# A change to a kernel

A Trainium2 kernel in raw Bass. Each change is traced through the code before it is run; then its result is given, and at the end why.

## The kernel

This version passes the check below. Parts that the changes do not touch are left out, as marked.

~~~python
from contextlib import ExitStack
import numpy as np
import concourse.bass as bass
from concourse import mybir
F32 = mybir.dt.float32
ALU = mybir.AluOpType
ACT = mybir.ActivationFunctionType
AX = mybir.AxisListType
P = 128
C = 2
H, DH = 16, 16
G = 8
NG = 32
NQ = 4
NC = 4
CLAMP = 256.0
EPS = 1e-8
SETUP = 11392
UNROLL = 6
PA_STYLE1, PA_STYLEK, PA_DEMOD1, PA_N = 0, 2, 4, 6
PB_STYLEO, PB_DEMODO, PB_ULAST, PB_U = 0, 2, 4, 5
def build(nc, xT, condT, from_cond, w3T, columns, dproj, uproj, kb, wdec, bdec, bdec_last, vmat, ident, outT):
    B, _, _, S = xT.shape
    D = C * P
    HID = uproj.shape[0]
    K = vmat.shape[0]
    CD = condT.shape[0]
    GAIN = float(np.float32(1.0) / np.sqrt(CD).astype(np.float32))
    SCALE = 1.0 / float(np.sqrt(DH))
    KP = HID // 2 + 2
    PB_N = PB_U + C * K
    NROW = 2 * HID + 2 * D + D
    R_DG, R_DB, R_UG, R_UB, R_DK = 0, HID, 2 * HID, 2 * HID + D, 2 * HID + 2 * D
    W = C * S
    assert W == 512 and S == 2 * P and D == H * DH
    with ExitStack() as ctx:
        def sb(name, shape, dt=F32):
            return ctx.enter_context(nc.sbuf_tensor(name, shape, dt))
        def psum(name):
            return ctx.enter_context(nc.psum_tensor(name, [P, W], F32))
        def sem(name):
            return ctx.enter_context(nc.semaphore(name))
        rows_dram = nc.dram_tensor("rows_dram", [B, NROW], F32).ap()
        v_dram = nc.dram_tensor("v_dram", [2, P, W], F32).ap()
        cond = sb("cond", [CD, B])
# ... lines 46 to 51 left out
        bds, bdl = sb("bds", [P, C, K]), sb("bdl", [P, 1])
        vms = sb("vms", [P, D])
        idn = sb("idn", [P, P])
        pa_all, pb_all = sb("pa_all", [P, B, PA_N]), sb("pb_all", [P, B, PB_N])
        bc = sb("bc", [P, 2, NROW])
        pa, pb = sb("pa", [P, PA_N]), sb("pb", [P, 2, PB_N])
        wd, wu = sb("wd", [P, C, HID]), sb("wu", [HID, D])
        w1, wk, wo = sb("w1", [P, C, D]), sb("wk", [P, 2, C, D]), sb("wo", [P, 2, C, D])
        xin = sb("xin", [P, 2, W])
        hid = sb("hid", [HID, S])
# ... lines 62 to 73 left out
        x3 = sb("x3", [P, 2, W])
        rr = sb("rr", [P, S])
        at = (D + 1) * K
        wds = su[:, 0:at]
# ... lines 78 to 80 left out
        rows = su[0:B, at:at + NROW]
        at += NROW
        rk0, rk1 = su[0:B, at:at + D], su[0:B, at + D:at + 2 * D]
        at += 2 * D
        def setup_columns(at, n):
            return su[:, at:at + n * C * B].rearrange("p (n c b) -> p n c b", n=n, c=C)
        sty, sty2 = setup_columns(at, 3), setup_columns(at + 3 * C * B, 3)
        at += 6 * C * B
        dem, dt1, dt2 = (setup_columns(at + 2 * C * B * n, 2) for n in range(3))
        assert at + 6 * C * B <= SETUP
        gbd, gbu = fcs[:, 3 * D:3 * D + 2 * HID], fcs[:, 3 * D + 2 * HID:]
        ps_h, ps_f, ps_1, ps_k = (psum(n) for n in ("ps_h", "ps_f", "ps_1", "ps_k"))
        ps_o = ps_k
        ps_g = ctx.enter_context(nc.psum_tensor("ps_g", [P, 4, W], F32))
        ps_s, ps_t, ps_a, ps_l = (ps_g[:, n, :] for n in range(4))
        LOW, LOWP = slice(HID, HID + K), slice(HID, HID + KP)
        ld_cond, ld_w3, ld_small = sem("ld_cond"), sem("ld_w3"), sem("ld_small")
        ld_gamma, ld_wdec = sem("ld_gamma"), [sem("ld_wdec0"), sem("ld_wdec1")]
        bc0_ready, bc1_ready = sem("bc0_ready"), sem("bc1_ready")
        rows_out = sem("rows_out")
        x_in = [sem("x_in0"), sem("x_in1")]
        bc_in = [sem("bc_in0"), sem("bc_in1")]
        out_st = [sem("out_st0"), sem("out_st1")]
        bk_in, bv_in, v_out = ([sem(n + "0"), sem(n + "1")] for n in ("bk_in", "bv_in", "v_out"))
        zero_m, zero_k, zero_v = sem("zero_m"), sem("zero_k"), sem("zero_v")
        su_pe, su_act, su_dve = sem("su_pe"), sem("su_act"), sem("su_dve")
        dec_done, dec_turned, dec_out = sem("dec_done"), sem("dec_turned"), sem("dec_out")
        pa_ready, pb_ready, w1_ready, wo_ready = sem("pa_ready"), sem("pb_ready"), sem("w1_ready"), sem("wo_ready")
        pb0_ready = sem("pb0_ready")
        wd_half, wu_half, wk_half = sem("wd_half"), sem("wu_half"), sem("wk_half")
        wd_ready, wu_ready, wk_ready = sem("wd_ready"), sem("wu_ready"), sem("wk_ready")
        down_done, up_done, l1_done, key_done = sem("down_done"), sem("up_done"), sem("l1_done"), sem("key_done")
        hid_ready, x1_ready, y1_ready, yc_ready, x2_ready = (
            sem("hid_ready"), sem("x1_ready"), sem("y1_ready"), sem("yc_ready"), sem("x2_ready"))
        kx_ready, ct_ready, km_ready, vt_ready = sem("kx_ready"), sem("ct_ready"), sem("km_ready"), sem("vt_ready")
        s_done, max_ready, sd_ready, ex_ready = sem("s_done"), sem("max_ready"), sem("sd_ready"), sem("ex_ready")
        sum_ready, inv_ready, pr_ready = sem("sum_ready"), sem("inv_ready"), sem("pr_ready")
        pt_ready, am_ready = sem("pt_ready"), sem("am_ready")
        av_done, on_ready, t_done, ot_ready = sem("av_done"), sem("on_ready"), sem("t_done"), sem("ot_ready")
        o_done, z_ready, x3_ready = sem("o_done"), sem("z_ready"), sem("x3_ready")
        o_half, x2o_ready, x3_half = sem("o_half"), sem("x2o_ready"), sem("x3_half")
        l3_half, xo_half = sem("l3_half"), sem("xo_half")
        r_done, rr_ready, l3_done, xo_ready = sem("r_done"), sem("rr_ready"), sem("l3_done"), sem("xo_ready")
        def after(eng, s, b, per=1):
            if isinstance(b, int) and b < 0:
                return
            eng.wait_ge(s, (b + 1) * per if per > 1 else b + 1)
        def pair_count(b, par):
            return (b - par) * 8 + 16
        def quarters_count(b, slot):
            return (b - slot) * (8 * NQ) + 16 * NQ
        N_SMALL = 7
        SU_STY, SU_STY2, SU_VARK, SU_ROWS, SU_VAR1, SU_DEMOD1, SU_PAIR, SU_VARO, SU_DEMODO, SU_LAST = 1, 2, 3, 7, 8, 13, 16, 17, 22, 23
        SA_SQK, SA_SQ, SA_ROOTK, SA_ROWS, SA_STY, SA_PA0, SA_ROOT1, SA_ROOTO = 1, 2, 3, 4, 5, 6, 7, 8
        SP_STY, SP_BC0, SP_VARK, SP_ROWS, SP_VAR1, SP_BC1, SP_DK, SP_VARO, SP_LAST = 1, 2, 3, 4, 5, 6, 7, 8, 9
        FIRST, LAST = 8, 26
        assert (LAST - FIRST) % UNROLL == 0 and LAST + 5 < B
        def has(b):
            return not isinstance(b, int) or 0 <= b < B
        def steps(eng, step):
            for i in range(-4, FIRST):
                step(i, i % UNROLL)
            with eng.Fori(FIRST, LAST - UNROLL + 1, UNROLL) as i:
                for j in range(UNROLL):
                    step(i + j, (FIRST + j) % UNROLL)
            for i in range(LAST, B - 3):
                step(i, i % UNROLL)
        block = ctx.enter_context(nc.Block())
        @block.sync
        def _(sp):
            sp.dma_start(cond[:, :], condT).then_inc(ld_cond, 16)
            sp.dma_start(fcs[:, 0:3 * D], from_cond[:, 0:3 * D]).then_inc(ld_cond, 16)
            sp.dma_start(cols[:, :, :], columns).then_inc(ld_cond, 16)
            sp.dma_start(w3s[:, :, :, :], w3T).then_inc(ld_w3, 16)
            small = [(dpj[:, :, :], dproj), (upj[:, :], uproj), (kbr[:, :], kb.to_broadcast([P, D])),
                     (bds[:, :, :], bdec), (bdl[LOW, :], bdec_last), (vms[LOW, :], vmat), (idn[:, :], ident)]
            assert len(small) == N_SMALL
            sp.wait_ge(zero_m, 1)
            for dst, src in small:
                sp.dma_start(dst, src).then_inc(ld_small, 16)
            sp.dma_start(xin[:, 0, :], xT[0].rearrange("p c s -> p (c s)")).then_inc(x_in[0], 16)
            sp.dma_start(xin[:, 1, :], xT[1].rearrange("p c s -> p (c s)")).then_inc(x_in[1], 16)
            sp.wait_ge(su_act, SA_ROWS)
            sp.dma_start(rows_dram[:, 0:R_DK], rows[:, 0:R_DK]).then_inc(rows_out, 16)
            sp.wait_ge(su_dve, SU_ROWS)
            sp.dma_start(rows_dram[:, R_DK:], rows[:, R_DK:]).then_inc(rows_out, 16)
            sp.wait_ge(rows_out, 32)
            def load(b, par):
                after(sp, x1_ready, b - 2)
                sp.dma_start(xin[:, par, :], xT[b].rearrange("p c s -> p (c s)")).then_inc(x_in[par], 16)
                if b >= 4:
                    after(sp, wk_ready, b - 2)
                after(sp, wd_ready, b - 2)
                after(sp, wu_ready, b - 2)
                sp.dma_start(bc[:, par, :], rows_dram[b:b + 1, :].to_broadcast([P, NROW])).then_inc(bc_in[par], 16)
            load(2, 0)
            load(3, 1)
            def keys_to_diagonal(b, slot):
                after(sp, ct_ready, b)
                after(sp, s_done, b - 2)
                for q in range(1 if b == B - 1 else 2):
                    for a in range(2):
                        part = slice(64 * q + a, 64 * q + 64, 2)
                        sp.dma_start(bk[part, slot, 2 * q + a, :], ct[part, :]).then_inc(bk_in[slot], 16)
            def values_out(b, slot):
                after(sp, vt_ready, b)
                if b >= 2:
                    sp.wait_ge(bv_in[slot], quarters_count(b - 2, slot))
                sp.dma_start(v_dram[slot], vt[:, slot, :]).then_inc(v_out[slot], 16)
            def values_to_diagonal(b, slot):
                sp.wait_ge(v_out[slot], pair_count(b, slot))
                after(sp, av_done, b - 2)
                by_quadrant = v_dram[slot].rearrange("(q r) (c f) -> c r q f", q=NQ, c=NC)
                for c in range(NC):
                    sp.dma_start(bv[32 * c:32 * c + 32, slot, c, :].rearrange("r (q f) -> r q f", q=NQ), by_quadrant[c]).then_inc(bv_in[slot], 16)
# ... lines 196 to 209 left out
            for c in range(C):
                sp.wait_ge(*((xo_half, 1) if c == 0 else (xo_ready, B)))
                sp.dma_start(outT[B - 1][:, c, :], xo[(B - 1) % 2][:, c * S:(c + 1) * S]).then_inc(out_st[(B - 1) % 2], 16)
            sp.wait_ge(out_st[0], 16 * B // 2)
            sp.wait_ge(out_st[1], 16 * B // 2 + 16)
        @block.tensor
        def _(pe):
            pe.wait_ge(ld_cond, 16 * 3)
            for n in range(3):
                for c in range(C):
                    mm = pe.matmul(ps_h[:, (n * C + c) * B:(n * C + c + 1) * B], afs[n][:, c * P:(c + 1) * P],
                                   cond[:, :], start=True, stop=True, skip_group_check=True)
            mm.then_inc(su_pe, 1)
            first, second = (cond[:, b:b + 1].to_broadcast([CD, P]) for b in range(2))
            pe.wait_ge(ld_gamma, 16)
            pe.matmul(ps_f[:, 0:2 * HID], first, gbd, start=True, stop=True)
            pe.matmul(ps_1[:, :], first, gbu, start=True, stop=True).then_inc(su_pe, 1)
            pe.wait_ge(su_act, SA_SQK)
            pe.wait_ge(su_dve, SU_STY2)
            for c in range(C):
                mm = pe.matmul(ps_g[0:B, 0, 0:D], sty2[:, 1, c, :], x3[:, 0, c * D:(c + 1) * D],
                               start=(c == 0), stop=(c == C - 1))
            mm.then_inc(su_pe, 1)
            pe.matmul(ps_g[0:B, 1, 0:2 * HID], cond[:, :], gbd, start=True, stop=True)
            pe.matmul(ps_g[0:B, 2, :], cond[:, :], gbu, start=True, stop=True).then_inc(su_pe, 1)
            pe.wait_ge(su_act, SA_SQ)
            pe.wait_ge(ld_small, 16 * N_SMALL)
            def second_scales():
                pe.wait_ge(su_act, SA_ROWS)
                pe.matmul(ps_g[:, 2, 0:2 * HID], second, gbd, start=True, stop=True)
                pe.matmul(ps_l, second, gbu, start=True, stop=True).then_inc(su_pe, 1)
            def first_key_demodulations():
                pe.wait_ge(su_dve, SU_ROWS)
                for b in range(2):
                    mm = pe.matmul(ps_g[:, 0, b * D:(b + 1) * D], idn[0:B, b:b + 1].to_broadcast([B, P]), rows[:, R_DK:R_DK + D],
                                   start=True, stop=True)
                mm.then_inc(su_pe, 1)
            def variances(out, n, sq):
                for o in range(C):
                    for c in range(C):
                        mm = pe.matmul(out[:, o * B:(o + 1) * B], sq[:, c * D + o * P:c * D + (o + 1) * P], sty2[:, n, c, :],
                                       start=(c == 0), stop=(c == C - 1), skip_group_check=True)
                mm.then_inc(su_pe, 1)
            def decoder(c):
                pe.wait_ge(ld_wdec[c], 16 * 4)
                after(pe, dec_turned, c - 1)
                of_half = wds[:, c * P * K:(c + 1) * P * K].rearrange("p (q h n) -> p q h n", q=4, h=2)
                for h in range(2):
                    for q in range(4):
                        mm = pe.matmul(ps_g[32 * q:32 * q + 32, 2 + h, 0:16 * K], cond[:, :],
                                       of_half[:, q, h, :], start=True, stop=True, skip_group_check=True)
                mm.then_inc(dec_done, 1)
            def decoder_last():
                pe.matmul(ps_h[LOW, 0:B], wds[:, D * K:(D + 1) * K], cond[:, :], start=True, stop=True,
                          skip_group_check=True).then_inc(su_pe, 1)
            def last_row(b):
                return min(b, B - 1) if isinstance(b, int) else b
            def down_and_l3_in(b, par, b3, slot):
                if has(b):
                    after(pe, wd_ready, b)
                    pe.wait_ge(x_in[par], pair_count(b, par))
                    after(pe, hid_ready, b - 1)
                last = isinstance(b3, int) and b3 >= B - 2
                if has(b3):
                    after(pe, pb_ready, b3)
                    if last:
                        pe.wait_ge(x3_half, b3 - (B - 3))
                    else:
                        after(pe, x3_ready, b3)
                    after(pe, rr_ready, b3 - 1)
                for c in range(C):
                    if last and c == 1:
                        after(pe, x3_ready, b3)
                    if has(b):
                        for n in range(HID // 32):
                            mm = pe.matmul(ps_h[32 * n:32 * n + 32, 0:S], wd[:, c, 32 * n:32 * n + 32], xin[:, par, c * S:(c + 1) * S],
                                           start=(c == 0), stop=(c == C - 1), skip_group_check=True)
                        if c == C - 1:
                            mm.then_inc(down_done, 1)
                    if has(b3):
                        mm = pe.matmul(ps_h[LOW, 0:S], pb[:, slot, PB_U + c * K:PB_U + (c + 1) * K], x3[:, slot, c * S:(c + 1) * S],
                                       start=(c == 0), stop=(c == C - 1), skip_group_check=True)
                        if c == C - 1:
                            mm.then_inc(r_done, 1)
            def up_and_l3_out(b, b3):
                if has(b):
                    after(pe, wu_ready, b)
                    after(pe, hid_ready, b)
                    after(pe, x1_ready, b - 1)
                if has(b3):
                    after(pe, rr_ready, b3)
                    after(pe, xo_ready, b3 - 1)
                for c in range(C):
                    if has(b):
                        mm = pe.matmul(ps_f[:, c * S:(c + 1) * S], wu[:, c * P:(c + 1) * P], hid[:, :],
                                       start=True, stop=True, skip_group_check=True)
                        if c == C - 1:
                            mm.then_inc(up_done, 1)
                    if has(b3):
                        last = isinstance(b3, int) and b3 == B - 1
                        if last and c == 1:
                            after(pe, ot_ready, b3)
                        mm = pe.matmul((ps_t if last and c == 1 else ps_l)[:, c * S:(c + 1) * S], vms[LOWP, c * P:(c + 1) * P], rr[LOWP, :],
                                       start=True, stop=True, skip_group_check=True)
                        if c == C - 1:
                            mm.then_inc(l3_done, 1)
                        elif isinstance(b3, int) and b3 == B - 1:
                            mm.then_inc(l3_half, 1)
            def l1(b):
                after(pe, w1_ready, b)
                after(pe, x1_ready, b)
                after(pe, y1_ready, b - 1)
                for o in range(C):
                    for c in range(C):
                        mm = pe.matmul(ps_1[:, o * S:(o + 1) * S], w1[:, c, o * P:(o + 1) * P],
                                       x1[:, c * S:(c + 1) * S], start=(c == 0), stop=(c == C - 1),
                                       skip_group_check=True)
                mm.then_inc(l1_done, 1)
# ... lines 328 to 358 left out
            def turn(b):
                after(pe, on_ready, b)
                after(pe, ot_ready, b - 1)
                for c in range(C):
                    for a in range(2):
                        mm = pe.transpose(ps_t[:, c * S + a * P:c * S + (a + 1) * P], on[:, a * D + c * P:a * D + (c + 1) * P], idn[:, :])
                mm.then_inc(t_done, 1)
# ... lines 366 to 390 left out
            def fill(i, j):
                down_and_l3_in(i + 4, j % 2, i - 2, j % 2)
                if i == -4:
                    variances(ps_k, 0, x2[:, 0, :])
                if i == -3:
                    pe.wait_ge(bc1_ready, 2)
                    variances(ps_t, 2, x2[:, 1, :])
                if i == -2:
                    decoder(0)
                if has(i + 1):
                    scores(i + 1, (j + 1) % 2)
                up_and_l3_out(i + 4, i - 2)
                if has(i + 3):
                    key(i + 3, (j + 3) % UNROLL, (j + 1) % 2)
                if i == -4:
                    second_scales()
                l1(i + 4)
                if i == -4:
                    first_key_demodulations()
            def step(i, j):
                late = i >= B - 3
                if i == B:
                    out_proj(i - 1, (j + 1) % 2)
                if i == 2:
                    pe.wait_ge(su_dve, SU_LAST)
                if has(i + 4) or has(i - 2):
                    down_and_l3_in(i + 4, j % 2, i - 2, j % 2)
                if has(i + 1):
                    scores(i + 1, (j + 1) % 2)
                if late and i < B - 1:
                    out_proj(i - 1, (j + 1) % 2)
                if late and has(i):
                    attend(i, j % 2)
                if i == B - 1:
                    out_proj(i - 1, (j + 1) % 2)
                if has(i + 4) or has(i - 2):
                    up_and_l3_out(i + 4, i - 2)
                if not late:
                    attend(i, j % 2)
                if has(i + 3):
                    key(i + 3, (j + 3) % UNROLL, (j + 1) % 2)
                if has(i):
                    turn(i)
                if has(i + 4):
                    l1(i + 4)
                if i < B - 4:
                    out_proj(i, j % 2)
                if i == 0:
                    after(pe, on_ready, 0)
                    decoder(1)
                    decoder_last()
# ... lines 442 to 445 left out
            def l3_in(b):
                down_and_l3_in(B, 0, b, b % 2)
            def l3_out(b):
                up_and_l3_out(B, b)
# ... lines 450 to 472 left out
        def _(act):
            def load_decoder(c):
                ends = [c * P * K + n * 32 * K for n in range(4)] + [P * K if c == 0 else (D + 1) * K]
                for at, end in zip(ends, ends[1:]):
                    act.dma_start(wds[:, at:end], wdec[:, at:end]).then_inc(ld_wdec[c], 16)
# ... lines 478 to 487 left out
            act.activation(rk1[:, :], rk0[:, :], ACT.Sqrt).then_inc(su_act, 1)
            act.wait_ge(su_pe, SP_ROWS)
            act.copy(rows[:, 0:2 * HID], ps_g[0:B, 1, 0:2 * HID])
            act.copy(rows[:, R_UG:R_UG + 2 * D], ps_g[0:B, 2, :]).then_inc(su_act, 1)
            def put_styles():
                act.wait_ge(su_dve, SU_STY)
                act.copy(pa_all[:, :, PA_STYLE1:PA_STYLE1 + 2].rearrange("p b c -> p c b"), sty[:, 0, :, :])
                act.copy(pa_all[:, :, PA_STYLEK:PA_STYLEK + 2].rearrange("p b c -> p c b"), sty[:, 1, :, :])
                act.copy(pb_all[:, :, PB_STYLEO:PB_STYLEO + 2].rearrange("p b c -> p c b"), sty[:, 2, :, :]).then_inc(su_act, 1)
                act.wait_ge(su_act, SA_STY)
                act.copy(pa[:, 0:PA_DEMOD1], pa_all[:, 0, 0:PA_DEMOD1]).then_inc(su_act, 1)
            def put_demodulation():
                act.wait_ge(su_dve, SU_DEMOD1)
                act.copy(pa[:, PA_DEMOD1:], pa_all[:, 0, PA_DEMOD1:]).then_inc(pa_ready, 1)
            def root(n, su):
                act.wait_ge(su_dve, su)
                act.activation(dt1[:, n, :, :], dem[:, n, :, :], ACT.Sqrt).then_inc(su_act, 1)
            def store(b, par):
                after(act, xo_ready, b)
                act.dma_start(outT[bass.ds(b, 1), :, :, :].rearrange("o p c s -> p (o c s)"), xo[par]).then_inc(out_st[par], 16)
            def mask_keys(b):
                if isinstance(b, int) and b == 0:
                    act.wait_ge(su_dve, SU_PAIR)
                after(act, ct_ready, b)
                after(act, s_done, b - 1)
                for x in range(2):
                    ins = act.activation(km[:, :].rearrange("p (u x h) -> p x u h", x=2, h=H)[:, x], ct[:, :].rearrange("p (u h) -> p u h", h=H), ACT.Copy, scale=odd[:, x:x + 1])
                ins.then_inc(km_ready, 1)
            def put_parameters(b):
                after(act, wk_ready, b - 1)
                after(act, y1_ready, b - 1)
                if isinstance(b, int) and b == 0:
                    act.wait_ge(su_act, SA_PA0)
                else:
                    act.copy(pa[:, :], pa_all[:, bass.ds(b, 1), :].rearrange("p o n -> p (o n)")).then_inc(pa_ready, 1)
            def make_w1(b):
                if not isinstance(b, int) or b > 0:
                    after(act, pa_ready, b)
                after(act, l1_done, b - 1)
                for c in range(C):
                    ins = act.activation(w1[:, c, :], w1s[:, c, :], ACT.Copy, scale=pa[:, PA_STYLE1 + c:PA_STYLE1 + c + 1])
                ins.then_inc(w1_ready, 1)
            def first_wo():
                act.wait_ge(su_act, SA_STY)
                act.copy(pb[:, 0, 0:PB_DEMODO], pb_all[:, 0, 0:PB_DEMODO]).then_inc(pb0_ready, 1)
                act.wait_ge(pb0_ready, 1)
                scale_wo(0)
            def first_demodulation():
                act.wait_ge(su_dve, SU_DEMODO)
                act.copy(pb[:, 0, PB_DEMODO:PB_ULAST], pb_all[:, 0, PB_DEMODO:PB_ULAST]).then_inc(pb0_ready, 1)
                act.wait_ge(pb0_ready, 2)
            def first_decoder():
                act.wait_ge(dec_out, 2)
                act.wait_ge(su_dve, SU_LAST)
                act.copy(pb[:, 0, PB_ULAST:], pb_all[:, 0, PB_ULAST:]).then_inc(pb_ready, 1)
            def make_wo(b, par):
                after(act, r_done, b - 2)
                after(act, rr_ready, b - 2)
                act.copy(pb[:, par, :], pb_all[:, bass.ds(b, 1), :].rearrange("p o n -> p (o n)")).then_inc(pb_ready, 1)
                after(act, pb_ready, b)
                after(act, o_done, b - 2)
                scale_wo(par)
            def scale_wo(par):
                for c in range(C):
                    ins = act.activation(wo[:, par, c, :], wos[:, c, :], ACT.Copy, scale=pb[:, par, PB_STYLEO + c:PB_STYLEO + c + 1])
                ins.then_inc(wo_ready, 1)
            def relu(b):
                after(act, down_done, b)
                after(act, up_done, b - 1)
                act.activation(hid[:, :], ps_h[0:HID, 0:S], ACT.Relu).then_inc(hid_ready, 1)
            def y(b):
                after(act, l1_done, b)
                after(act, pa_ready, b)
                after(act, yc_ready, b - 1)
                for c in range(C):
                    ins = act.activation(y1[:, c * S:(c + 1) * S], ps_1[:, c * S:(c + 1) * S], ACT.Identity,
                                         scale=pa[:, PA_DEMOD1 + c:PA_DEMOD1 + c + 1], bias=b1s[:, c:c + 1])
                ins.then_inc(y1_ready, 1)
            def mask_probs(b):
                after(act, pt_ready, b)
                after(act, av_done, b - 1)
                for x in range(2):
                    ins = act.activation(am[:, :].rearrange("p (u x h) -> p x u h", x=2, h=H)[:, x], pt[:, :].rearrange("p (u h) -> p u h", h=H), ACT.Copy, scale=pair[:, x:x + 1])
                ins.then_inc(am_ready, 1)
            def exp(b):
                after(act, sd_ready, b)
                after(act, pr_ready, b - 1)
                after(act, sum_ready, b - 1)
                act.activation(ex, sc, ACT.Exp, scale=SCALE).then_inc(ex_ready, 1)
            def take_turned(b):
                after(act, t_done, b)
                if isinstance(b, int) and b == B - 1:
                    after(act, ex_ready, b)
                else:
                    after(act, o_done, b - 1)
                act.copy(sc if isinstance(b, int) and b == B - 1 else ot, ps_t).then_inc(ot_ready, 1)
            def z(b, par):
                after(act, o_done, b)
                after(act, x3_ready, b - 1)
                for c in range(C):
                    ins = act.activation(zz[:, c * S:(c + 1) * S], ps_o[:, c * S:(c + 1) * S], ACT.Identity,
                                         scale=pb[:, par, PB_DEMODO + c:PB_DEMODO + c + 1], bias=obs[:, c:c + 1])
                ins.then_inc(z_ready, 1)
            def r(b, par):
                after(act, r_done, b)
                after(act, l3_done, b - 1)
                if isinstance(b, int) and b == 0:
                    act.wait_ge(zero_m, 3)
                act.activation(rr[LOW, :], ps_h[LOW, 0:S], ACT.Identity, bias=pb[LOW, par, PB_ULAST:PB_ULAST + 1]).then_inc(rr_ready, 1)
            def fill(i, j):
                relu(i + 4)
                if i == -4:
                    put_styles()
                put_parameters(i + 4)
                make_w1(i + 4)
                if i == -3:
                    root(1, SU_VARO)
                if i == -4:
                    load_decoder(1)
                    root(0, SU_VAR1)
                    act.wait_ge(su_pe, SP_BC1)
                    act.copy(bc[:, 1, 0:2 * HID], ps_g[:, 2, 0:2 * HID]).then_inc(bc1_ready, 1)
                    act.copy(bc[:, 1, R_UG:R_UG + 2 * D], ps_l).then_inc(bc1_ready, 1)
                    put_demodulation()
                if has(i + 1):
                    exp(i + 1)
                    mask_keys(i + 2)
                y(i + 4)
                if i == -3:
                    mask_keys(0)
            def step(i, j):
                if isinstance(i, int) and i < 0:
                    fill(i, j)
                    return
                if isinstance(i, int) and i == 1:
                    first_demodulation()
                late = isinstance(i, int) and i >= B - 3
                if isinstance(i, int) and i == B:
                    z(i - 1, (j + 1) % 2)
                if has(i + 4):
                    put_parameters(i + 4)
                    relu(i + 4)
                if isinstance(i, int) and i == 0:
                    mask_probs(0)
                if has(i - 1) and not late:
                    z(i - 1, (j + 1) % 2)
                if has(i + 4):
                    make_w1(i + 4)
                if has(i + 1):
                    exp(i + 1)
                if late and i < B:
                    z(i - 1, (j + 1) % 2)
                if has(i + 2):
                    mask_keys(i + 2)
                if isinstance(i, int) and i == 0:
                    first_wo()
                if isinstance(i, int) and i == 1:
                    first_decoder()
                if has(i) and not (isinstance(i, int) and i == 0):
                    make_wo(i, j % 2)
                if has(i):
                    take_turned(i)
                if has(i - 2):
                    store(i - 2, j % 2)
                if has(i + 4):
                    y(i + 4)
                if has(i + 1):
                    mask_probs(i + 1)
# ... lines 656 to 686 left out
            def make_x2(b, slot):
                after(pool, yc_ready, b)
                after(pool, x1_ready, b)
                after(pool, x3_ready, b - UNROLL)
                after(pool, key_done, b - UNROLL)
                pool.tensor_tensor(x2[:, slot, :], x1[:, :], yc[:, :], ALU.add).then_inc(x2_ready, 1)
            def decoder_bias(c):
                pool.wait_ge(dec_turned, c + 1)
                pool.wait_ge(ld_small, 16 * N_SMALL)
                dst = pb_all[:, :, PB_U + c * K:PB_U + (c + 1) * K]
                pool.tensor_tensor(dst, dst, bds[:, c, :].unsqueeze(1).to_broadcast([P, B, K]), ALU.add).then_inc(dec_out, 1)
            def probs(b):
                after(pool, inv_ready, b)
                after(pool, ex_ready, b)
                after(pool, pt_ready, b - 1)
                pool.tensor_tensor(pr.rearrange("p (u j) -> p u j", j=H), ex.rearrange("p (u j) -> p u j", j=H),
                                   sinv[:, :].unsqueeze(2).to_broadcast([P, NG, H]), ALU.mult).then_inc(pr_ready, 1)
            def make_x3(b, slot, par):
                after(pool, z_ready, b)
                after(pool, x2_ready, b)
                after(pool, xo_ready, b - 2)
                pool.tensor_tensor(x3[:, par, :], x2[:, slot, :], zz, ALU.add).then_inc(x3_ready, 1)
# ... lines 709 to 731 left out
            def scale_up(b, par):
                row = bc[:, par, :]
                if isinstance(b, int) and b == 1:
                    pool.wait_ge(bc1_ready, 2)
                after(pool, up_done, b - 1)
                pool.tensor_tensor(wu[:, :], upj[:, :], row[0:HID, R_UG:R_UG + D], ALU.mult).then_inc(wu_half, 1)
                after(pool, wu_half, b)
                pool.tensor_tensor(wu[:, :], wu[:, :], row[0:HID, R_UB:R_UB + D], ALU.add).then_inc(wu_ready, 1)
            def fill(i, j):
                scale_down(i + 5, (j + 1) % 2)
                scale_up(i + 5, (j + 1) % 2)
                if has(i + 1):
                    probs(i + 1)
                make_x2(i + 4, (j + 4) % UNROLL)
                if i == -1:
                    decoder_bias(0)
            def step(i, j):
                if isinstance(i, int) and i < 0:
                    fill(i, j)
                    return
                if has(i + 3) and not (isinstance(i, int) and i == 0):
                    make_x2(i + 3, (j + 3) % UNROLL)
                if has(i + 4):
                    make_wk(i + 4, j % 2)
                if isinstance(i, int) and i == 1:
                    decoder_bias(1)
                if has(i + 5):
                    scale_down(i + 5, (j + 1) % 2)
                if has(i + 1):
                    probs(i + 1)
                if has(i - 1):
                    make_x3(i - 1, (j - 1) % UNROLL, (j + 1) % 2)
                if has(i + 5):
                    scale_up(i + 5, (j + 1) % 2)
# ... lines 766 to 776 left out
        def _(dve):
            count = [0]
            def setup(ins):
                count[0] += 1
                ins.then_inc(su_dve, 1)
                dve.wait_ge(su_dve, count[0])
            dve.wait_ge(su_pe, SP_STY)
            dve.wait_ge(ld_cond, 16 * 3)
            styles = ps_h[:, 0:3 * C * B].rearrange("p (n c b) -> p n c b", n=3, c=C)
# ... lines 786 to 794 left out
            def newton(var, root, tmp, out):
                yield dve.reciprocal(tmp, root)
                yield dve.tensor_tensor(root, tmp, tmp, ALU.mult)
                yield dve.scalar_tensor_tensor(out=root, in0=root, scalar=-0.5, in1=var, op0=ALU.mult, op1=ALU.mult)
                yield dve.scalar_tensor_tensor(out=out, in0=root, scalar=1.5, in1=tmp, op0=ALU.add, op1=ALU.mult)
            dve.wait_ge(su_pe, SP_VARK)
            setup(dve.tensor_scalar(rk0[:, :], ps_g[0:B, 0, 0:D], EPS, None, ALU.add))
            assert count[0] == SU_VARK
# ... lines 803 to 806 left out
            def variances(n, ps, made):
                dve.wait_ge(su_pe, made)
                setup(dve.tensor_scalar(dem[:, n, :, :].rearrange("p c b -> p (c b)"), ps[:, 0:C * B], EPS, None, ALU.add))
            def demodulation(n, root, dst):
                dve.wait_ge(su_act, root)
                var, first, tmp = (t[:, n, :, :].rearrange("p c b -> p (c b)") for t in (dem, dt1, dt2))
                for ins in newton(var, first, tmp, var):
                    setup(ins)
                setup(dve.tensor_copy(dst.rearrange("p b c -> p c b"), dem[:, n, :, :]))
            def first_demodulation():
                variances(0, ps_k, SP_VAR1)
                assert count[0] == SU_VAR1
                demodulation(0, SA_ROOT1, pa_all[:, :, PA_DEMOD1:PA_DEMOD1 + 2])
                assert count[0] == SU_DEMOD1
            def output_variances():
                variances(1, ps_t, SP_VARO)
                assert count[0] == SU_VARO
            def output_demodulation():
                demodulation(1, SA_ROOTO, pb_all[:, :, PB_DEMODO:PB_DEMODO + 2])
                assert count[0] == SU_DEMODO
            def rows_of_pairs():
                dve.wait_ge(ld_small, 16 * N_SMALL)
                setup(dve.tensor_reduce(pair[:, :], idn[:, :].rearrange("p (m x) -> p x m", x=2), AX.X, ALU.max))
                setup(dve.tensor_reduce(odd2[:, :, :], idn[:, :].rearrange("p (q x e) -> p x q e", q=2, x=2), AX.X, ALU.max))
                setup(dve.tensor_reduce(odd[:, :], odd2[:, :, :], AX.X, ALU.max))
                assert count[0] == SU_PAIR
            def decoder_last():
                dve.wait_ge(zero_m, 2)
                dve.wait_ge(ld_small, 16 * N_SMALL)
                dve.wait_ge(su_pe, SP_LAST)
                setup(dve.tensor_scalar(pb_all[LOW, :, PB_ULAST], ps_h[LOW, 0:B], bdl[LOW, 0:1], None, ALU.add))
                assert count[0] == SU_LAST
            def turn_decoder(c):
                dve.wait_ge(zero_m, 2)
                dve.wait_ge(dec_done, c + 1)
                at = PB_U + c * K
                dve.transpose(pb_all[:, :, at:at + K].rearrange("p b k -> p k b"),
                              ps_g[:, 2:4, 0:16 * K].rearrange("p h (f k) -> p k h f", k=K)).then_inc(dec_turned, 1)
            def make_wk(b, par):
                after(dve, pa_ready, b)
                after(dve, key_done, b - 2)
                if b < 2:
                    dve.wait_ge(su_pe, SP_DK)
                    demod = ps_g[:, 0, b * D:(b + 1) * D]
                else:
                    dve.wait_ge(bc_in[par], pair_count(b - 2, par))
                    demod = bc[:, par, R_DK:R_DK + D]
                for c in range(C):
                    ins = dve.scalar_tensor_tensor(out=wk[:, par, c, :], in0=wks[:, c, :], scalar=pa[:, PA_STYLEK + c:PA_STYLEK + c + 1],
                                                   in1=demod, op0=ALU.mult, op1=ALU.mult)
                ins.then_inc(wk_ready, 1)
            def make_x1(b, par):
                after(dve, up_done, b)
                after(dve, l1_done, b - 1)
                after(dve, x2_ready, b - 1)
                dve.scalar_tensor_tensor(out=x1[:, :], in0=xin[:, par, :], scalar=2.0, in1=ps_f[:, :],
                                         op0=ALU.mult, op1=ALU.add).then_inc(x1_ready, 1)
            def clip(b):
                after(dve, y1_ready, b)
                after(dve, x2_ready, b - 1)
                dve.tensor_scalar(yc[:, :], y1[:, :], -CLAMP, CLAMP, ALU.max, ALU.min).then_inc(yc_ready, 1)
            def take_keys(b):
                after(dve, key_done, b)
                after(dve, ct_ready, b - 1)
                after(dve, vt_ready, b - 1)
                dve.tensor_tensor(kx[:, :].rearrange("p (a f) -> p a f", a=2), ps_k[:, :].rearrange("p (a f) -> p a f", a=2),
                                  kbr[:, :].unsqueeze(1).to_broadcast([P, 2, D]), ALU.add).then_inc(kx_ready, 1)
            def turn_keys(b, slot):
                after(dve, kx_ready, b)
                after(dve, km_ready, b - 1)
                if not isinstance(b, int) or b >= 1:
                    dve.wait_ge(bk_in[1 - slot], quarters_count(b - 1, 1 - slot))
                dve.transpose(ct[:, :].rearrange("p (u h) -> p h u", h=H),
                              kx[:, :].rearrange("p (a h d) -> p h d a", a=2, h=H)).then_inc(ct_ready, 1)
            def turn_values(b, slot):
                after(dve, kx_ready, b)
                if not isinstance(b, int) or b >= 2:
                    dve.wait_ge(v_out[slot], pair_count(b - 2, slot))
                dve.transpose(vt[:, slot, :].rearrange("p (u d) -> p d u", d=DH),
                              kx[:, :].rearrange("p (a j d) -> p d j a", a=2, j=H)).then_inc(vt_ready, 1)
            def softmax_max(b):
                after(dve, s_done, b)
                dve.tensor_reduce(smax[:, :], ps_s.rearrange("p (u j) -> p u j", j=H), AX.X, ALU.max).then_inc(max_ready, 1)
            def softmax_shift(b):
                after(dve, max_ready, b)
                after(dve, ex_ready, b - 1)
                dve.tensor_tensor(sc.rearrange("p (u j) -> p u j", j=H), ps_s.rearrange("p (u j) -> p u j", j=H),
                                  smax[:, :].unsqueeze(2).to_broadcast([P, NG, H]), ALU.subtract).then_inc(sd_ready, 1)
            def softmax_sum(b):
                after(dve, ex_ready, b)
                dve.tensor_reduce(ssum[:, :], ex.rearrange("p (u j) -> p u j", j=H), AX.X, ALU.add).then_inc(sum_ready, 1)
            def softmax_inverse(b):
                after(dve, sum_ready, b)
                after(dve, pr_ready, b - 1)
                dve.reciprocal(sinv[:, :], ssum[:, :]).then_inc(inv_ready, 1)
            def turn_probs(b):
                after(dve, pr_ready, b)
                after(dve, am_ready, b - 1)
                dve.transpose(pt[:, :].rearrange("p (v e) -> p v e", e=2 * H),
                              pr.rearrange("p (v a j) -> p v j a", a=2, j=H)).then_inc(pt_ready, 1)
            def turn_attended(b):
                after(dve, av_done, b)
                after(dve, t_done, b - 1)
                dve.transpose(on.rearrange("p (r h d) -> p d r h", r=2, h=H),
                              ps_a.rearrange("p (m c d) -> p d c m", c=NC, d=DH)).then_inc(on_ready, 1)
            def r(b, par):
                after(dve, r_done, b)
                after(dve, pb_ready, b)
                after(dve, l3_done, b - 1)
                if isinstance(b, int) and b == 0:
                    dve.wait_ge(zero_m, 3)
                dve.tensor_scalar(rr[LOW, :], ps_h[LOW, 0:S], pb[LOW, par, PB_ULAST:PB_ULAST + 1], None, ALU.add).then_inc(rr_ready, 1)
            def make_out(b, par):
                after(dve, l3_done, b)
                after(dve, x3_ready, b)
                if not isinstance(b, int) or b >= 2:
                    dve.wait_ge(out_st[par], (b - par) * 8)
                dve.tensor_tensor(xo[par], x3[:, par, :], ps_l, ALU.add).then_inc(xo_ready, 1)
            def fill(i, j):
                if i == -2:
                    turn_decoder(0)
                if has(i + 1):
                    softmax_max(i + 1)
                    softmax_shift(i + 1)
                make_x1(i + 4, j % 2)
                if i == -4:
                    first_demodulation()
                if has(i + 1):
                    softmax_sum(i + 1)
                    softmax_inverse(i + 1)
                if has(i + 1):
                    turn_probs(i + 1)
                make_wk(i + 4, j % 2)
                if has(i + 3):
                    take_keys(i + 3)
                if i == -1:
                    clip(i + 4)
                if has(i + 3):
                    turn_keys(i + 3, (j + 1) % 2)
                if i == -3:
                    output_demodulation()
                if i < -1:
                    clip(i + 4)
                if i == -4:
                    rows_of_pairs()
                    output_variances()
                if has(i + 3):
                    turn_values(i + 3, (j + 1) % 2)
            def step(i, j):
                if isinstance(i, int) and i < 0:
                    fill(i, j)
                    return
                if has(i + 3) and not (isinstance(i, int) and i == 0):
                    clip(i + 3)
                if isinstance(i, int) and i == 1:
                    turn_decoder(1)
                    decoder_last()
                if has(i - 2):
                    r(i - 2, j % 2)
                if has(i + 1):
                    softmax_max(i + 1)
                    softmax_shift(i + 1)
                if has(i + 4):
                    make_x1(i + 4, j % 2)
                if has(i):
                    turn_attended(i)
                if has(i + 1):
                    softmax_sum(i + 1)
                    softmax_inverse(i + 1)
                if has(i + 3):
                    take_keys(i + 3)
                if has(i - 2):
                    make_out(i - 2, j % 2)
                if has(i + 1):
                    turn_probs(i + 1)
                if has(i + 3):
                    turn_keys(i + 3, (j + 1) % 2)
                    turn_values(i + 3, (j + 1) % 2)
# ... lines 985 to 1000 left out
            def add_bias(b, x2o):
                after(dve, x2_ready, B - 1)
                after(dve, vt_ready, B - 1)
                for c in range(C):
                    ins = dve.tensor_scalar(x2o[:, halves[c]], x2[:, b % UNROLL, halves[c]], obs[:, c:c + 1], None, ALU.add)
                ins.then_inc(x2o_ready, 1)
# ... lines 1007 to 1033 left out
def kernel(x, cond_512, L0_cond_down_project, L0_cond_down_gamma, L0_cond_down_beta, L0_cond_up_project,
# ... lines 1035 to 1041 left out
    B, S, D = x.shape
    K = L3_cond_V.shape[0]
    def chunks(w):
        w = _np.asarray(w)
        return w.reshape(D // 128, 128, -1).transpose(1, 0, 2)
    def column(v):
        return _np.asarray(v).reshape(D // 128, 128).T
# ... lines 1049 to 1069 left out
    args = [nc.dram_tensor(n, a.shape, _mybir.dt.from_np(a.dtype), kind="ExternalInput").ap() for n, a in arrays.items()]
    args.append(nc.dram_tensor("outT", arrays["xT"].shape, _mybir.dt.float32, kind="ExternalOutput").ap())
# ... lines 1072 to 1076 left out
~~~

## The check

Each version is built for the chip and then run in the instruction-level simulator with its race detector on. The run must end, and the outputs must be finite and agree with the reference within bounds. A version can fail by a data race, a semaphore race, a deadlock, NaN or inf, wrong values, a read of memory that it has not written, or a refusal by the build. The simulator fills memory that was never written with NaN and refuses most reads of bytes that still belong to an earlier tile.

## Change 1, to the kernel above

~~~diff
--- before.py
+++ after.py
@@ -94,6 +94,8 @@
         ps_g = ctx.enter_context(nc.psum_tensor("ps_g", [P, 4, W], F32))
         ps_s, ps_t, ps_a, ps_l = (ps_g[:, n, :] for n in range(4))
         LOW, LOWP = slice(HID, HID + K), slice(HID, HID + KP)
+        LAST_Q = slice(HID + 32, HID + 32 + K)
+        TOP, BOTTOM = slice(0, HID), slice(HID, P)
         ld_cond, ld_w3, ld_small = sem("ld_cond"), sem("ld_w3"), sem("ld_small")
         ld_gamma, ld_wdec = sem("ld_gamma"), [sem("ld_wdec0"), sem("ld_wdec1")]
         bc0_ready, bc1_ready = sem("bc0_ready"), sem("bc1_ready")
@@ -129,7 +131,7 @@
             return (b - par) * 8 + 16
         def quarters_count(b, slot):
             return (b - slot) * (8 * NQ) + 16 * NQ
-        N_SMALL = 7
+        N_SMALL = 8
         SU_STY, SU_STY2, SU_VARK, SU_ROWS, SU_VAR1, SU_DEMOD1, SU_PAIR, SU_VARO, SU_DEMODO, SU_LAST = 1, 2, 3, 7, 8, 13, 16, 17, 22, 23
         SA_SQK, SA_SQ, SA_ROOTK, SA_ROWS, SA_STY, SA_PA0, SA_ROOT1, SA_ROOTO = 1, 2, 3, 4, 5, 6, 7, 8
         SP_STY, SP_BC0, SP_VARK, SP_ROWS, SP_VAR1, SP_BC1, SP_DK, SP_VARO, SP_LAST = 1, 2, 3, 4, 5, 6, 7, 8, 9
@@ -137,6 +139,10 @@
         assert (LAST - FIRST) % UNROLL == 0 and LAST + 5 < B
         def has(b):
             return not isinstance(b, int) or 0 <= b < B
+        def split(b):
+            if isinstance(b, int) and b < 6:
+                return S if b == 5 else P
+            return S - HID
         def steps(eng, step):
             for i in range(-4, FIRST):
                 step(i, i % UNROLL)
@@ -153,7 +159,7 @@
             sp.dma_start(cols[:, :, :], columns).then_inc(ld_cond, 16)
             sp.dma_start(w3s[:, :, :, :], w3T).then_inc(ld_w3, 16)
             small = [(dpj[:, :, :], dproj), (upj[:, :], uproj), (kbr[:, :], kb.to_broadcast([P, D])),
-                     (bds[:, :, :], bdec), (bdl[LOW, :], bdec_last), (vms[LOW, :], vmat), (idn[:, :], ident)]
+                     (bds[:, :, :], bdec), (bdl[LOW, :], bdec_last), (bdl[LAST_Q, :], bdec_last), (vms[LOW, :], vmat), (idn[:, :], ident)]
             assert len(small) == N_SMALL
             sp.wait_ge(zero_m, 1)
             for dst, src in small:
@@ -260,10 +266,25 @@
                                        of_half[:, q, h, :], start=True, stop=True, skip_group_check=True)
                 mm.then_inc(dec_done, 1)
             def decoder_last():
-                pe.matmul(ps_h[LOW, 0:B], wds[:, D * K:(D + 1) * K], cond[:, :], start=True, stop=True,
-                          skip_group_check=True).then_inc(su_pe, 1)
+                for rows in (LOW, LAST_Q):
+                    mm = pe.matmul(ps_h[rows, 0:B], wds[:, D * K:(D + 1) * K], cond[:, :], start=True, stop=True,
+                                   skip_group_check=True)
+                mm.then_inc(su_pe, 1)
             def last_row(b):
                 return min(b, B - 1) if isinstance(b, int) else b
+            def down_part(b, par, c, rows, tokens):
+                for n in range(HID // 32):
+                    mm = pe.matmul(ps_h[rows.start + 32 * n:rows.start + 32 * n + 32, tokens], wd[:, c, 32 * n:32 * n + 32],
+                                   xin[:, par, c * S + tokens.start:c * S + tokens.stop],
+                                   start=(c == 0), stop=(c == C - 1), skip_group_check=True)
+                return mm
+            def l3_part(b3, slot, c):
+                for n, rows in enumerate((LOW, LAST_Q)):
+                    mm = pe.matmul(ps_h[rows, 0:P], pb[:, slot, PB_U + c * K:PB_U + (c + 1) * K],
+                                   x3[:, slot, c * S + n * P:c * S + (n + 1) * P],
+                                   start=(c == 0), stop=(c == C - 1), skip_group_check=True)
+                if c == C - 1:
+                    mm.then_inc(r_done, 1)
             def down_and_l3_in(b, par, b3, slot):
                 if has(b):
                     after(pe, wd_ready, b)
@@ -277,20 +298,20 @@
                     else:
                         after(pe, x3_ready, b3)
                     after(pe, rr_ready, b3 - 1)
+                at = split(b)
+                if has(b):
+                    down_part(b, par, 0, TOP, slice(0, at))
                 for c in range(C):
                     if last and c == 1:
                         after(pe, x3_ready, b3)
-                    if has(b):
-                        for n in range(HID // 32):
-                            mm = pe.matmul(ps_h[32 * n:32 * n + 32, 0:S], wd[:, c, 32 * n:32 * n + 32], xin[:, par, c * S:(c + 1) * S],
-                                           start=(c == 0), stop=(c == C - 1), skip_group_check=True)
-                        if c == C - 1:
-                            mm.then_inc(down_done, 1)
                     if has(b3):
-                        mm = pe.matmul(ps_h[LOW, 0:S], pb[:, slot, PB_U + c * K:PB_U + (c + 1) * K], x3[:, slot, c * S:(c + 1) * S],
-                                       start=(c == 0), stop=(c == C - 1), skip_group_check=True)
-                        if c == C - 1:
-                            mm.then_inc(r_done, 1)
+                        l3_part(b3, slot, c)
+                if has(b):
+                    mm = down_part(b, par, 1, TOP, slice(0, at))
+                    if at < S:
+                        for c in range(C):
+                            mm = down_part(b, par, c, BOTTOM, slice(at, S))
+                    mm.then_inc(down_done, 1)
             def up_and_l3_out(b, b3):
                 if has(b):
                     after(pe, wu_ready, b)
@@ -554,7 +575,11 @@
             def relu(b):
                 after(act, down_done, b)
                 after(act, up_done, b - 1)
-                act.activation(hid[:, :], ps_h[0:HID, 0:S], ACT.Relu).then_inc(hid_ready, 1)
+                at = split(b)
+                ins = act.activation(hid[:, 0:at], ps_h[TOP, 0:at], ACT.Relu)
+                if at < S:
+                    ins = act.activation(hid[:, at:S], ps_h[BOTTOM, at:S], ACT.Relu)
+                ins.then_inc(hid_ready, 1)
             def y(b):
                 after(act, l1_done, b)
                 after(act, pa_ready, b)
@@ -593,7 +618,9 @@
                 after(act, l3_done, b - 1)
                 if isinstance(b, int) and b == 0:
                     act.wait_ge(zero_m, 3)
-                act.activation(rr[LOW, :], ps_h[LOW, 0:S], ACT.Identity, bias=pb[LOW, par, PB_ULAST:PB_ULAST + 1]).then_inc(rr_ready, 1)
+                for n, rows in enumerate((LOW, LAST_Q)):
+                    ins = act.activation(rr[LOW, n * P:(n + 1) * P], ps_h[rows, 0:P], ACT.Identity, bias=pb[rows, par, PB_ULAST:PB_ULAST + 1])
+                ins.then_inc(rr_ready, 1)
             def fill(i, j):
                 relu(i + 4)
                 if i == -4:
@@ -834,7 +861,9 @@
                 dve.wait_ge(zero_m, 2)
                 dve.wait_ge(ld_small, 16 * N_SMALL)
                 dve.wait_ge(su_pe, SP_LAST)
-                setup(dve.tensor_scalar(pb_all[LOW, :, PB_ULAST], ps_h[LOW, 0:B], bdl[LOW, 0:1], None, ALU.add))
+                for rows in (LOW, LAST_Q):
+                    ins = dve.tensor_scalar(pb_all[rows, :, PB_ULAST], ps_h[rows, 0:B], bdl[rows, 0:1], None, ALU.add)
+                setup(ins)
                 assert count[0] == SU_LAST
             def turn_decoder(c):
                 dve.wait_ge(zero_m, 2)
@@ -915,7 +944,11 @@
                 after(dve, l3_done, b - 1)
                 if isinstance(b, int) and b == 0:
                     dve.wait_ge(zero_m, 3)
-                dve.tensor_scalar(rr[LOW, :], ps_h[LOW, 0:S], pb[LOW, par, PB_ULAST:PB_ULAST + 1], None, ALU.add).then_inc(rr_ready, 1)
+                if has(b + 6):
+                    after(dve, down_done, b + 6)
+                for n, rows in enumerate((LOW, LAST_Q)):
+                    ins = dve.tensor_scalar(rr[LOW, n * P:(n + 1) * P], ps_h[rows, 0:P], pb[rows, par, PB_ULAST:PB_ULAST + 1], None, ALU.add)
+                ins.then_inc(rr_ready, 1)
             def make_out(b, par):
                 after(dve, l3_done, b)
                 after(dve, x3_ready, b)
~~~

### Trace

1. The diff, in order.
 - New slices: `LAST_Q` (HID+32 up), `TOP` (0:HID), `BOTTOM` (HID:P).
 - `N_SMALL` 7 to 8, with one more `bdl` load into `LAST_Q`.
 - `split(b)`: P for b<5, S for b=5, else S-HID.
 - PE `decoder_last`: a second matmul into `ps_h[LAST_Q, 0:B]`.
 - `down_part` and `l3_part`: ps_h is repartitioned and the matmuls reordered; `down_done` and `r_done` move.
 - ACT `relu`: two activations, the second from `ps_h[BOTTOM, at:S]`.
 - ACT `r`: two halves, from `LOW` and `LAST_Q`.
 - DVE `decoder_last`: two writes into `pb_all`.
 - DVE `r`: a new wait on `down_done`, then two halves.

2. Shapes. `ps_g[32 * q:32 * q + 32, ...]` receives a matmul with stationary `cond` [CD, B], so B = 32, which satisfies LAST+5 = 31 < 32. The 32-wide pieces and `KP = HID // 2 + 2` fit HID = 64 and K = 32; the exact sizes come from the shapes of `uproj` and `vmat`. Then TOP is quadrants 0-1, BOTTOM quadrants 2-3, LOW quadrant 2 and LAST_Q quadrant 3. All starts are 0, 32, 64 or 96, legal column tiles. `BOTTOM` has HID rows, matching `hid`.

3. Small loads. The list now has eight entries and the assert agrees. Every printed wait uses `16 * N_SMALL` = 128, and eight loads give 128. The `bdl` write follows `sp.wait_ge(zero_m, 1)`. `bdl[LAST_Q]` is read only by DVE `decoder_last`, after that full count. Closed.

4. Does a `start=True` destroy an open group? At step i=2 (b=6, b3=0, at=192) PE issues down c=0 on TOP, columns 0:192; l3 c=0 on LOW and LAST_Q, columns 0:128; l3 c=1 on both; down c=1 on TOP; then BOTTOM c=0 and c=1, columns 192:256. The Trainium skill's PSUM page says that start clears bits, not data, over the bank and the written quadrants. BOTTOM's start clears quadrants 2-3 only after both l3 groups have finished, and their columns 0:128 keep their data. TOP's groups are in other quadrants. Values hold.

5. `decoder_last`. PE writes quadrants 2-3, columns 0:32, at the end of step 0. `relu(4)` read BOTTOM columns 128:256, but PE passed `after(pe, hid_ready, 4)` in `up_and_l3_out(4, -2)` earlier. At step 1, b=5 gives at=S, so PE stays in TOP while DVE reads quadrants 2-3. At step 2 PE waits `su_dve` for SU_LAST. On DVE the second instruction carries the one increment, so the count stays 23; VectorE's queue is strict FIFO, and `pb_all` has its `zero_m` wait in front. ACT's copy into `pb[:, 0, PB_ULAST:]` covers all partitions, so `pb[LAST_Q]` is supplied. Closed.

6. Setup region. `ps_h` columns 0:192 hold the styles. PE passes `su_dve` SU_STY2 before any down matmul; the instructions between SU_STY and SU_STY2 are left out, but count 1 is the styles result that ACT copies. At i=-4, at=128, BOTTOM columns 128:256 come after it. No printed conflict.

7. Does the new DVE wait deadlock? `r(0)` at step 2 waits `down_done` >= 7. Down(6) sits in the same PE call as l3_in(0), behind the same waits: wd_ready 6, x_in, hid_ready 5, pb_ready 0, x3_ready 0. None is made by DVE after `r(0)` in that step in the printed lines; `scale_down` is left out. In the middle, i=14, `r(12)` waits for down(18), produced by PE step 14. At i=28, b3=26 and b+6=32, so `has` is false and no down exists. No cycle.

8. PE against DVE in quadrants 2-3: BOTTOM's matmuls follow `r_done`, so the wait on `down_done` is what keeps DVE's reads off them. For the next step, PE waits `rr_ready` of b3-1 and `hid_ready` of b-1 before writing. At i=28 the `hid_ready(31)` wait is absent, but `up_and_l3_out(31, ...)` made it in step 27. Closed.

9. ACT against DVE in quadrants 2-3. Before, `relu` read `ps_h[0:HID]`, quadrants 0-1, and `r` read LOW, quadrant 2. Now at step 2 `relu(6)` reads `ps_h[BOTTOM, 192:256]`, quadrants 2-3, and `r(0)` reads LOW and LAST_Q, columns 0:128, the same quadrants of the same bank. Is there an order? `relu(6)` waits `down_done` >= 7 and `up_done` of 5. `r(0)` waits r_done, pb_ready, l3_done of -1 (skipped), zero_m and `down_done` >= 7. Neither waits on the other: `relu` never names `rr_ready`, and DVE `r` never names `hid_ready`.

10. Could a third engine order them? `hid_ready(6)` is awaited by PE in `up_and_l3_out(6, 0)`, which also awaits `rr_ready(0)`; both feed PE after the reads, so neither read is ordered before the other. The same single increment of `down_done` releases both, so the new wait tends to start them together. The PSUM page counts ScalarE-read with VectorE-read on one bank and quadrant as a collision, disjoint columns included, with wrong data for colliding readers. The pair recurs on every iteration from i=2 to i=27.

11. Remaining operands. `rr[LOW, 128:256]` is written from PSUM quadrant 3 with `pb[LAST_Q]` as scalar: one SBUF input, legal, and `vms[LOWP]` still meets `rr[LOWP]`. `hid` is written in two pieces with the increment on the second, in strict FIFO. ACT's `r` is called only from left-out lines, so its neighbours cannot be checked.

12. Arithmetic, counts and PE ordering close. What stays open is the ACT/DVE bank conflict in `ps_h` quadrants 2-3, first at step 2, between `ps_h[BOTTOM, at:S]` and `ps_h[rows, 0:P]`. The forecast is a PSUM bank conflict; the doubt is whether the detector counts two reads, as the hardware does. If it does not, no other fault was found.

Verdict before the run: it fails with a data race (chance of passing: 45 in 100).

### Result

The version failed with a data race.

~~~text
PsumBankConflict: PSUM bank conflict (core 0): Activation READ(ps_h) and the earlier DVE READ(ps_h) both use PSUM bank 0, partitions 64-95, and nothing orders them: the earlier instruction is DVE instruction #84 and engine Activation is only synchronized with DVE instructions through #80.
Prior Instruction I-6700 : DVE TensorScalarPtr wait:S[down_done]>=7 out=[dt.float32@rr_set+16384:[[256, 30], [1, 128]]] in=[dt.float32@ps_h_set+32768:[[512, 30], [1, 128]], dt.float32@pb_set+8324:[[130, 30], [1, 1]]] op0=AluOpType.add reverse0=False op1=AluOpType.bypass reverse1=False apply_transpose=False is_tensor_scalar_addr=False is_scalar_tensor_tensor=False is_tensor_tensor_scan=False negate_second_output=False 
Current Instruction I-5039 : ACT Activation out=[dt.float32@hid_set+192:[[256, 64], [1, 64]]] in=[dt.float32@ps_h_set+32960:[[512, 64], [1, 64]], 0, 1, 0] func=ActivationFunctionType.Relu  update:S[hid_ready]++1
~~~

## Trying a fix

Steps 9 and 10 found this fault: DVE #84 is `r(0)`, released by `down_done`>=7; the ACT read at columns 192:256 is `relu(6)`, which knows DVE only through #80. A repair must order `relu`'s `BOTTOM` read after `r(b - 6)`, using `rr_ready`.

~~~diff
--- before.py
+++ after.py
@@ -579,4 +579,5 @@
                 ins = act.activation(hid[:, 0:at], ps_h[TOP, 0:at], ACT.Relu)
                 if at < S:
+                    after(act, rr_ready, b - 6)
                     ins = act.activation(hid[:, at:S], ps_h[BOTTOM, at:S], ACT.Relu)
                 ins.then_inc(hid_ready, 1)
~~~

`rr_ready` is raised on DVE's second half, so both reads precede `relu`'s `BOTTOM` read; PE's `hid_ready` wait orders the next `r` after it. The new risk is a deadlock, yet `r(i - 2)` needs only ACT work from earlier steps in the printed lines: `pb_ready`, `y1_ready`, `km_ready`. Blocks 0 to 4 skip the negative wait, and block 5 has no second half. Left-out lines and a hidden second conflict remain the doubt. Chance of passing: 82 in 100.

The patched version passed the check.

The run confirms that the `rr_ready` wait clears the conflict; the patched version was not run on a chip. The patch cures the fault; the second half of `relu(b)`, and the ACT work queued behind it, now starts only after `r(b - 6)`. "A repair must order `relu`'s `BOTTOM` read after `r(b - 6)`" is too strong: either order separates the reads, so `r` could instead wait for `hid_ready` at b + 6 (not run). The try's list of ACT work is not complete: through PE, `r(i - 2)` also needs `hid_ready` at i + 3 and `z_ready` at i - 2, but both come from earlier steps too.

## Why change 1 failed

The deciding rule is bank × quadrant, from the message and the Trainium skill's PSUM page. Before the change ACT `relu` read quadrants 0 and 1 and DVE `r` read quadrant 2; those different quadrants were the protection. By that page, overlapping reads would be expected to spoil the values on a chip (not run).

The trace in hindsight. The forecast was right. Step 9 decided it by naming both reads and their waits, and step 10 showed that PE orders neither before the other.

Step 2 is false in "K = 32": the message prints 30 rows for `ps_h`, `rr` and `pb`, so K = 30, `LOW` is partitions 64 to 93 and `LAST_Q` 96 to 125. The quadrants, and so the finding, stand.

The result settles the doubt in step 12: the detector does count two reads. Step 7 left `scale_down` unseen, and step 11 left ACT's `r` unseen; neither bears on the reported pair. The patched version passed, so no second fault showed behind the first.

To carry over. When a change moves part of a PSUM result into another quadrant, list every engine that reads or writes that bank × quadrant and require an order between each pair, two reads by ScalarE and VectorE included. A shared producer's semaphore releases both readers and orders neither.
